# A change to a kernel

A Trainium2 kernel in Tile. Each change is traced through the code before it is run; then its result is given, and at the end why.

## The inputs

From the reference program:

~~~python
kernel_name = 'mk_conv_attn_hybrid_d2_conv_nchw256_1e4387'
~~~

The reference program's inputs, by name, type and shape:

~~~text
x: float32 [4, 256, 64, 64]
L0_conv_w_off: float32 [27, 256, 3, 3]
L0_conv_b_off: float32 [27]
L0_conv_w_conv: float32 [256, 256, 3, 3]
L1_attn_gamma: float32 [256]
L1_attn_beta: float32 [256]
L1_attn_Wq: float32 [256, 256]
L1_attn_Wk: float32 [256, 256]
L1_attn_Wv: float32 [256, 256]
L1_attn_Wg: float32 [256, 256]
L1_attn_bg: float32 [256]
L1_attn_Wo: float32 [256, 256]
L1_attn_bo: float32 [256]
L1_ffn_router_w: float32 [8, 256]
L1_ffn_w1: float32 [8, 256, 256]
L1_ffn_b1: float32 [8, 256]
L1_ffn_w2: float32 [8, 256, 256]
L1_ffn_b2: float32 [8, 256]
~~~

## The kernel

This version passes the check below. Parts that the changes do not touch are left out, as marked.

~~~python
import math
from contextlib import ExitStack
import concourse.bass as bass
import concourse.tile as tile
from concourse import mybir
from concourse.masks import make_identity
from concourse._compat import with_exitstack
F32 = mybir.dt.float32
I32 = mybir.dt.int32
AF = mybir.ActivationFunctionType
ALU = mybir.AluOpType
AX = mybir.AxisListType
PSUM = bass.MemoryType.PSUM
DRAM = bass.MemoryType.DRAM
P = 128
B, C, H, W = 4, 256, 64, 64
HW = H * W
NCH = C // P
K2 = 9
NR = HW // P
# ... lines 21 to 24 left out
NE = 8
BLK = 512
NT = BLK // P
RB = BLK // W
STEPS = NR * K2
NGB = 8
AHEAD = NGB + 1
LOAD_AHEAD = 6
FIRST = 32
PERIOD = 22
# ... lines 35 to 44 stand in the diff
def conv_attn_moe_kernel(
    ctx: ExitStack,
    tc: tile.TileContext,
    x: bass.AP,
    w_off: bass.AP,
    b_off: bass.AP,
    w_conv: bass.AP,
    gamma: bass.AP,
    beta: bass.AP,
    wq: bass.AP,
    wk: bass.AP,
    wv: bass.AP,
    wg: bass.AP,
    bg: bass.AP,
    wo: bass.AP,
    bo: bass.AP,
    router_w: bass.AP,
    w1: bass.AP,
    b1: bass.AP,
    w2: bass.AP,
    b2: bass.AP,
    out: bass.AP,
):
    nc = tc.nc
    V, S, T, G = nc.vector, nc.scalar, nc.tensor, nc.gpsimd
    const = ctx.enter_context(tc.tile_pool(name="const", bufs=1))
    dram = ctx.enter_context(tc.tile_pool(name="dram", bufs=1, space=DRAM))
    ident = const.tile([P, P], F32, name="ident")
# ... lines 73 to 75 left out
    def block_diagonal(pool, name, size, value):
# ... lines 77 to 79 left out
        G.affine_select(
            out=mv, in_=mv, compare_op=ALU.is_ge, fill=0.0, base=0,
            pattern=[[-size, P // size], [0, size]], channel_multiplier=1,
        )
        G.affine_select(
            out=mv, in_=mv, compare_op=ALU.is_ge, fill=0.0, base=size - 1,
            pattern=[[size, P // size], [0, size]], channel_multiplier=-1,
# ... lines 87 to 90 left out
        with nc.allow_non_contiguous_dma(reason="a small vector, one element per partition"):
# ... lines 92 to 96 left out
    def load_weight(pool, ap, name):
        t = pool.tile([P, NCH, ap.shape[1]], F32, name=name)
        nc.sync.dma_start(t, ap.rearrange("(ch p) o -> p ch o", p=P))
        return t
    issued = []
    def in_turn(ins, others):
        for other in others:
            tc.add_manual_dep(
                ins.ins, other.ins.name,
                mybir.DependencyInfo(mybir.DependencyClass.NoSync, mybir.DependencyReason.DATA),
                reason="order of issue",
            )
# ... lines 109 to 117 left out
    def layernorm(pool, dst, src, name, twice=False):
# ... lines 119 to 130 left out
    t1 = [
        [dram.tile([BLK, C], F32, name=f"t1_{b}_{j}") for j in range(NBLK)]
        for b in range(B)
    ]
    with ExitStack() as actx:
# ... lines 136 to 143 left out
        ps_tp = actx.enter_context(tc.tile_pool(name="ps_tp", bufs=4, space=PSUM))
        ps_om = actx.enter_context(tc.tile_pool(name="ps_om", bufs=2, space=PSUM))
# ... lines 146 to 161 left out
        for ch in range(NCH):
# ... lines 163 to 201 left out
        def pieces(b):
# ... lines 203 to 216 left out
            def group_of(src):
                pm.append(ps_om.tile([P, NCH], F32, name=f"pm{b}_{len(pm)}", tag="om"))
# ... lines 219 to 224 left out
            def shift():
                V.scalar_tensor_tensor(nb, gm, -1.0, rs, ALU.mult, ALU.mult)
# ... lines 227 to 243 left out
            def block(q):
# ... lines 245 to 247 left out
                def norm(ch):
# ... lines 249 to 256 left out
                    S.activation(
                        t["xs"][:, ch, lo - y0 : hi - y0], xrv[:, ch, lo:hi], AF.Identity,
                        bias=nb[:, ch : ch + 1], scale=rs[:, ch : ch + 1],
                    )
                def turn(i):
                    xc = t["xs"][:, :, 1 : RB + 1].rearrange("p ch y x -> p ch (y x)")
                    t["tp"] = ps_tp.tile([P, C], F32, name=f"tpx{b}_{q}_{i}", tag="tp")
# ... lines 264 to 294 left out
                def shifted(kj):
                    ps = slice(kj * QUAD, (kj + 1) * QUAD)
                    to = slice(max(0, 1 - kj), W - max(0, kj - 1))
# ... lines 298 to 312 left out
                at = n + q * PERIOD
# ... lines 314 to 337 left out
            def placed():
                V.tensor_tensor(
                    tmp("pos", "pos"),
                    om[:, :, : 2 * K2].rearrange("p r (k two) -> p two r k", two=2),
                    grid, ALU.add,
                )
# ... lines 344 to 411 left out
        def turned(n):
            s = ss.pop(n)
            tps[n] = ps_tp.tile([P, C], F32, name=f"tps{n}", tag="tp")
            for ch in range(NCH):
                T.transpose(
                    tps[n][:, ch * P : (ch + 1) * P], s[:, ch * P : (ch + 1) * P], ident
                )
# ... lines 419 to 447 left out
        order = {nc.vector.engine, nc.scalar.engine, nc.tensor.engine, nc.gpsimd.engine}
        with tc.manual_schedule(engines=order):
# ... lines 450 to 456 left out
            for n in range(total + 2):
                b, at = divmod(n + LOAD_AHEAD, STEPS)
# ... lines 459 to 479 left out
    state = [
        [state_pool.tile([P, BLK * C // P], F32, name=f"st{b}_{j}") for j in range(NBLK)]
        for b in range(B)
# ... lines 483 to 485 left out
    def token_major(b, j):
        return state[b][j].rearrange("p (t c) -> p t c", c=C)
    def transpose_in(psum_pool, src, name):
        for ch in range(NCH):
            tp = psum_pool.tile([P, BLK], F32, name=f"{name}_{ch}", tag="tp")
            for i in range(NT):
                T.transpose(
                    tp[:, i * P : (i + 1) * P], src[:, i, ch * P : (ch + 1) * P], ident
                )
            yield ch, tp
    att_pool = ctx.enter_context(tc.tile_pool(name="att", bufs=1))
    att = att_pool.tile([P, NCH, B, B], F32, name="att")
    def project(psum_pool, w, src, ch, name):
        ps = psum_pool.tile([P, BLK], F32, name=name, tag="mm")
        for ci in range(NCH):
            T.matmul(
                ps, w[:, ci, ch * P : (ch + 1) * P], src[:, ci, :],
# ... lines 503 to 508 stand in the diff
        bs = bctx.enter_context(tc.tile_pool(name="b_s", bufs=2))
        bqk = bctx.enter_context(tc.tile_pool(name="b_qk", bufs=2 * B + 3))
        ps_tp = bctx.enter_context(tc.tile_pool(name="ps_tpb", bufs=3, space=PSUM))
        ps_mm = bctx.enter_context(tc.tile_pool(name="ps_mmb", bufs=4, space=PSUM))
# ... lines 513 to 518 stand in the diff
            for b in range(B):
                t = bt.tile([P, NT, C], F32, name=f"bt{b}_{j}", tag="t")
                nc.sync.dma_start(t, t1[b][j].rearrange("(t p) c -> p t c", p=P))
                layernorm(bs, t, t, f"l1_{b}_{j}", twice=True)
                mn = channel_major(b, j)
                for ch, tp in transpose_in(ps_tp, t, f"tpb{b}_{j}"):
                    S.activation(
                        mn[:, ch, :], tp, AF.Identity,
                        scale=gamma_c[:, ch : ch + 1], bias=beta_c[:, ch : ch + 1],
                    )
                q = bqk.tile([P, NCH, BLK], F32, name=f"q{b}_{j}", tag="qk")
                k = bqk.tile([P, NCH, BLK], F32, name=f"k{b}_{j}", tag="qk")
                for w, dst, n in ((wq_sb, q, "q"), (wk_sb, k, "k")):
                    for ch in range(NCH):
                        S.copy(dst[:, ch, :], project(ps_mm, w, mn, ch, f"p{n}{b}_{j}_{ch}"))
                qs.append(q)
                ks.append(k)
            for s_ in range(B):
                for t_ in range(B):
                    for ch in range(NCH):
                        junk = bs.tile([P, BLK], F32, name=f"junk{s_}{t_}{ch}_{j}", tag="junk")
                        V.scalar_tensor_tensor(
                            junk, qs[s_][:, ch, :], 1.0, ks[t_][:, ch, :],
                            ALU.mult, ALU.mult,
                            accum_out=parts[:, ch, s_ * B + t_, j : j + 1],
                        )
        per_ch = bw.tile([P, NCH, B * B], F32, name="per_ch")
        V.tensor_reduce(per_ch, parts, AX.X, ALU.add)
        pl = ps_mm.tile([P, NCH * B * B], F32, name="pl", tag="mm")
        T.matmul(pl, head_sum, per_ch.rearrange("p ch n -> p (ch n)"), start=True, stop=True)
        rows = NCH * B
        lg = bw.tile([P, rows, B], F32, name="lg")
        V.tensor_scalar(lg, pl.rearrange("p (r t) -> p r t", t=B), ATT_SCALE, None, ALU.mult)
        mx = bw.tile([P, rows], F32, name="mx")
        V.tensor_reduce(mx, lg, AX.X, ALU.max)
        V.tensor_tensor(
            lg, lg, mx.unsqueeze(2).to_broadcast([P, rows, B]), ALU.subtract
        )
        S.activation(lg, lg, AF.Exp)
        V.tensor_reduce(mx, lg, AX.X, ALU.add)
        V.reciprocal(mx, mx)
        V.tensor_tensor(
# ... lines 561 to 568 stand in the diff
    G.iota(rank_i, pattern=[[-1, NE]], base=NE, channel_multiplier=0)
    rank = route_pool.tile([P, NE], F32, name="rank")
    V.tensor_copy(rank, rank_i)
    base0_i = route_pool.tile([P, NE], I32, name="base0_i")
    G.iota(base0_i, pattern=[[CAP, NE]], base=0, channel_multiplier=0)
    base0 = route_pool.tile([P, NE], F32, name="base0")
# ... lines 575 to 588 stand in the diff
    place_i = route_pool.tile([P, NT], I32, name="place_i")
    G.iota(place_i, pattern=[[1, NT]], base=0, channel_multiplier=NT)
# ... lines 591 to 596 stand in the diff
        return ap.unsqueeze(1).to_broadcast([P, NG, NE])
    def first_max(pool, lg, name, which):
        m = pool.tile([P, NG], F32, name=f"m{which}_{name}", tag=f"top_m{which}")
        V.tensor_reduce(m, lg, AX.X, ALU.max)
        oh = pool.tile([P, NG, NE], F32, name=f"oh{which}_{name}", tag=f"top_oh{which}", bufs=1)
        V.tensor_tensor(oh, lg, over_experts(m), ALU.is_equal)
        V.tensor_tensor(oh, oh, over_tiles(rank), ALU.mult)
        mr = pool.tile([P, NG], F32, name=f"mr{which}_{name}", tag=f"top_mr{which}")
# ... lines 605 to 626 stand in the diff
                    os_[j, s_] = bt.tile(
                        [P, NCH, BLK], F32, name=f"mix{s_}_{j}", tag="o", bufs=B
                    )
            for ch in range(NCH):
                pv = project(ps_mm, wv_sb, channel_major(t_, j), ch, f"pv{t_}_{j}_{ch}")
                for s_ in range(B):
                    o, a = os_[j, s_][:, ch, :], att[:, ch, s_, t_ : t_ + 1]
                    if t_ == 0:
                        S.activation(o, pv, AF.Copy, scale=a)
                    else:
                        V.scalar_tensor_tensor(o, pv, a, o, ALU.mult, ALU.add)
        def gate(j, b):
            g = gs[j, b] = bt.tile([P, NCH, BLK], F32, name=f"gate{b}_{j}", tag="g")
            for ch in range(NCH):
                S.activation(
                    g[:, ch, :],
# ... lines 643 to 657 stand in the diff
                V.tensor_tensor(o[:, ch, :], o[:, ch, :], g[:, ch, :], ALU.mult)
        def output(j, b):
            o = os_.pop((j, b))
            for i in range(0, NT, 2):
                po = ps_mm.tile([P, 2, C], F32, name=f"po{b}_{j}_{i}", tag="mm")
                pos_[j, b, i] = po
                for n in range(2):
                    for ch in range(NCH):
                        T.matmul(
# ... lines 667 to 669 left out
        def added(j, b):
            t2 = token_major(b, j)
            for i in range(0, NT, 2):
                V.tensor_tensor(
                    t2[:, i : i + 2, :], pos_.pop((j, b, i)), ts.pop((j, b, i)), ALU.add
                )
        def stats(j, b):
            t2 = token_major(b, j)
            st = bs.tile([P, NT, V.BN_STATS_DIM], F32, name=f"l3st{b}_{j}", tag="ln_st")
            mv = bs.tile([P, NT, V.BN_AGGR_DIM], F32, name=f"l3mv{b}_{j}", tag="ln_mv")
            for i in range(NT):
                V.bn_stats(st[:, i, :], t2[:, i, :])
                V.bn_aggr(mv[:, i, :], st[:, i, :])
            r = rstd_of(bs, mv[:, :, 1], NT, f"l3_{b}_{j}")
            in_turn(issued[-1], scattered)
            scattered.clear()
            lns[j, b] = r, mv
        def shift(j, b):
            r, mv = lns[j, b]
            nb = bs.tile([P, NT], F32, name=f"l3nb{b}_{j}", tag="ln_nb")
            V.scalar_tensor_tensor(nb, mv[:, :, 0], -1.0, r, ALU.mult, ALU.mult)
# ... lines 691 to 697 stand in the diff
            r, nb = lns.pop((j, b))
            for i in range(NT):
                S.activation(
                    u[:, i, :C], t2[:, i, :], AF.Identity,
# ... lines 702 to 708 stand in the diff
            uT = uTs.pop((j, b))
            pr = ps_s.tile([NE, BLK], F32, name=f"pr{b}_{j}", tag="small")
            for ch in range(NCH):
                T.matmul(
                    pr, rw_sb[:, ch, :], uT[:, ch, :], start=(ch == 0), stop=(ch == NCH - 1),
                )
            lTs[j, b] = bs.tile([NE, BLK], F32, name=f"lT{b}_{j}", tag="lT", bufs=1)
            S.copy(lTs[j, b], pr)
        def logits_back(j, b):
            lT = lTs.pop((j, b))
            if b == 0:
                pls[j] = ps_s.tile([P, NG, NE], F32, name=f"pl{j}", tag="pl")
            for i in range(NT):
                T.transpose(
                    pls[j][:, b * NT + i, :], lT[:, i * P : (i + 1) * P], ident[:NE, :NE]
                )
        picked = {}
        def pick(j):
            lg = bs.tile([P, NG, NE], F32, name=f"lg{j}", tag="lg", bufs=1)
            V.tensor_copy(lg, pls.pop(j))
            m1, oh1, mr1 = first_max(bs, lg, f"{j}", 1)
            V.scalar_tensor_tensor(lg, oh1, -3.0e38, lg, ALU.mult, ALU.add)
            m2, oh2, _ = first_max(bs, lg, f"{j}", 2)
            dl = bs.tile([P, NG], F32, name=f"dl{j}", tag="dl")
            V.tensor_tensor(dl, m1, m2, ALU.subtract)
            S.activation(gates[:, j, 0], dl, AF.Sigmoid)
            S.activation(gates[:, j, 1], dl, AF.Sigmoid, scale=-1.0)
            for b in range(B):
                S.copy(us[j, b][:, :, C + 1], mr1[:, b * NT : (b + 1) * NT])
            c = bs.tile([P, NE, NG], F32, name=f"c{j}", tag="c", bufs=1)
            V.tensor_tensor(c.rearrange("p e n -> p n e"), oh1, oh2, ALU.add)
            upto = bs.tile([P, NE, NG], F32, name=f"upto{j}", tag="upto", bufs=1)
            V.tensor_tensor_scan(
                upto.rearrange("p e n -> p (e n)"),
                same_expert.rearrange("p e n -> p (e n)"),
                c.rearrange("p e n -> p (e n)"), 0.0, ALU.mult, ALU.add,
            )
            picked[j] = c, upto, oh1, oh2
        def count(j):
            c, upto, oh1, oh2 = picked[j]
            pp = ps_s.tile([P, NE * NG + NE], F32, name=f"pp{j}", tag="small")
            of_tiles = pp[:, : NE * NG]
            T.matmul(of_tiles, ones, upto.rearrange("p e n -> p (e n)"), start=True, stop=False)
            T.matmul(
                of_tiles, not_earlier, c.rearrange("p e n -> p (e n)"), start=False, stop=True
            )
            T.matmul(pp[:, NE * NG :], ones, upto[:, :, NG - 1], start=True, stop=True)
            picked[j] = pp, oh1, oh2
        waiting = []
# ... lines 758 to 764 stand in the diff
                ALU.add,
            )
            after = bs.tile([P, NE], F32, name=f"base{j}", tag="base")
            V.tensor_tensor(after, pp[:, NE * NG :], base, ALU.add)
            bases[j] = after
            slots = bs.tile([P, 2, NG], I32, name=f"slots{j}", tag="slots")
            for k, oh in enumerate((oh1, oh2)):
                V.tensor_tensor(oh, oh, pos, ALU.mult)
# ... lines 773 to 784 stand in the diff
                in_turn(s, issued[-1:])
                scattered.append(s)
                tc.declare_no_dep(s.ins, group="scatter", reason="disjoint rows")
                tc.add_to_no_dep_group("scatter", s.ins)
        def block(j):
            now, last = j < NBLK, j > 0
            if last:
# ... lines 792 to 804 stand in the diff
                logits_back(j - 1, 2)
            if now:
                value(j, 2)
            if last:
                logits(j - 1, 3)
            if now:
                gate(j, 0)
            if last:
                logits_back(j - 1, 3)
# ... lines 814 to 818 left out
                output(j, 0)
            if last:
                pick(j - 1)
            if now:
                gate(j, 2)
            if last:
                count(j - 1)
            if now:
                added(j, 0)
# ... lines 828 to 833 stand in the diff
                scatter(4)
                shift(j, 0)
                normed(j, 0)
                gate(j, 3)
                added(j, 1)
# ... lines 839 to 846 stand in the diff
                normed(j, 1)
                output(j, 3)
                added(j, 2)
                stats(j, 2)
# ... lines 851 to 857 stand in the diff
                normed(j, 2)
# ... lines 859 to 1034 stand in the diff
    from concourse.bass_utils import run_bass_kernel_spmd
    a = {n: np.asarray(v) for n, v in inputs.items()}
    laid = {
        "x": a["x"],
        "w_off": a["L0_conv_w_off"].transpose(1, 2, 3, 0).reshape(C, K2, NOFF),
        "b_off": a["L0_conv_b_off"],
        "w_conv": a["L0_conv_w_conv"].transpose(1, 2, 3, 0).reshape(C, K2, C),
        "gamma": a["L1_attn_gamma"],
        "beta": a["L1_attn_beta"],
        "wq": a["L1_attn_Wq"],
# ... lines 1045 to 1050 left out
        "router_w": a["L1_ffn_router_w"].T,
        "w1": a["L1_ffn_w1"],
        "b1": a["L1_ffn_b1"].T,
        "w2": a["L1_ffn_w2"],
# ... lines 1055 to 1058 left out
    for name, v in laid.items():
        v = np.ascontiguousarray(v)
        arrays[f"in_{name}"] = v
        args.append(
            nc.dram_tensor(f"in_{name}", v.shape, mybir.dt.from_np(v.dtype), kind="ExternalInput").ap()
        )
    args.append(nc.dram_tensor("out_0", (B, C, H, W), F32, kind="ExternalOutput").ap())
# ... lines 1066 to 1069 left out
~~~

## The check

Each version is built for the chip and then run in the instruction-level simulator with its race detector on. The run must end, and the outputs must be finite and agree with the reference within bounds. A version can fail by a data race, a semaphore race, a deadlock, NaN or inf, wrong values, a read of memory that it has not written, or a refusal by the build. The simulator fills memory that was never written with NaN and refuses most reads of bytes that still belong to an earlier tile. Tile gives a tile its slot at its first write; tiles of one tag take their slots in the order in which the code first writes them, while other ready work may be reordered; a deadlock over slots is found when the kernel is built. The race detector takes semaphore waits and drains, with what follows from them, as order. Queue order serves between TensorE's matmuls and transposes, except in the row-tile case below; on another engine it does not order a compute instruction's write after an earlier compute instruction's read, whatever the distance. It also counts as data races, when nothing orders them, two engines on one PSUM bank and 32-partition quadrant, reads included; two matmuls from different row tiles of one tiling mode into one bank and quadrant; and two Pool instructions in which different Q7 cores both read or both write the same 16 partitions, the cores being counted from each operand's start partition. A wait on an engine's compute instruction covers its earlier compute instructions. Most reads of SBUF or PSUM bytes last written under another tensor's name are refused, padding included.

## Change 1, to the kernel above

~~~diff
--- before.py
+++ after.py
@@ -35,10 +35,15 @@
 NBLK = HW // BLK
 GROUP = 8
 EPS = 1e-5
-TOK = B * HW
-CAP = TOK + BLK
-NTILE = (2 * TOK + NE * (BLK - 1)) // BLK
+HALVES = 2
+HB = NBLK // HALVES
+TOK = B * HB * BLK
+TB = 256
+NTB = TB // P
+CAP = TOK + TB
+NTILE = (2 * TOK + NE * (TB - 1)) // TB
 NG = B * NT
+WROW = 4 * C + 2 + C
 ROW = C + 4
 ATT_SCALE = 1.0 / math.sqrt(DHEAD) / math.sqrt(HW)
 @with_exitstack
@@ -503,6 +508,7 @@
                 start=(ci == 0), stop=(ci == NCH - 1),
             )
         return ps
+    experts = dram.tile([NE, P, WROW], F32, name="experts")
     with ExitStack() as bctx:
         bw = bctx.enter_context(tc.tile_pool(name="b_w", bufs=1))
         bt = bctx.enter_context(tc.tile_pool(name="b_t", bufs=3))
@@ -513,6 +519,20 @@
         wq_sb = load_weight(bw, wq, "wq_sb")
         wk_sb = load_weight(bw, wk, "wk_sb")
         head_sum = block_diagonal(bw, "head_sum", DHEAD, 1.0)
+        for e in range(NE):
+            for n, w in enumerate((w1, w2)):
+                nc.sync.dma_start(
+                    experts[e, :, n * 2 * C : (n + 1) * 2 * C].rearrange(
+                        "p (ch o) -> p ch o", ch=NCH
+                    ),
+                    w[e].rearrange("(ch p) o -> p ch o", p=P),
+                )
+            with nc.allow_non_contiguous_dma(reason="a small vector, one element per partition"):
+                nc.sync.dma_start(
+                    experts[e, :, 4 * C : 4 * C + 2],
+                    b1.rearrange("(ch p) e -> p ch e", p=P)[:, :, e],
+                )
+            nc.sync.dma_start(experts[e, :, 4 * C + 2 :], b2[e].partition_broadcast(P))
         parts = bw.tile([P, NCH, B * B, NBLK], F32, name="parts")
         for j in range(NBLK):
             qs, ks = [], []
@@ -561,8 +581,8 @@
             att.rearrange("p ch s t -> p (ch s) t"), lg,
             mx.unsqueeze(2).to_broadcast([P, rows, B]), ALU.mult,
         )
-    xs_rows = dram.tile([NE * CAP + BLK, ROW], F32, name="xs_rows")
-    ys_rows = dram.tile([2 * TOK, C], F32, name="ys_rows")
+    xs_rows = [dram.tile([NE * CAP + TB, ROW], F32, name=f"xs_rows{g}") for g in range(HALVES)]
+    ys_rows = [dram.tile([2 * TOK, C], F32, name=f"ys_rows{g}") for g in range(HALVES)]
     route_pool = ctx.enter_context(tc.tile_pool(name="route", bufs=1))
     gates = route_pool.tile([P, NBLK, 2, NG], F32, name="gates")
     rank_i = route_pool.tile([P, NE], I32, name="rank_i")
@@ -575,14 +595,12 @@
     V.tensor_copy(base0, base0_i)
     ones = route_pool.tile([P, P], F32, name="ones")
     G.memset(ones, 1.0)
-    earlier = route_pool.tile([P, P], F32, name="earlier")
-    G.memset(earlier, 1.0)
+    not_earlier = route_pool.tile([P, P], F32, name="not_earlier")
+    G.memset(not_earlier, -1.0)
     G.affine_select(
-        out=earlier, in_=earlier, compare_op=ALU.is_gt, fill=0.0, base=0,
-        pattern=[[1, P]], channel_multiplier=-1,
+        out=not_earlier, in_=not_earlier, compare_op=ALU.is_ge, fill=0.0, base=0,
+        pattern=[[-1, P]], channel_multiplier=1,
     )
-    not_earlier = route_pool.tile([P, P], F32, name="not_earlier")
-    V.tensor_tensor(not_earlier, earlier, ones, ALU.subtract)
     same_expert = route_pool.tile([P, NE, NG], F32, name="same_expert")
     G.memset(same_expert, 1.0)
     G.memset(same_expert[:, :, 0:1], 0.0)
@@ -591,6 +609,9 @@
     place = route_pool.tile([P, NT, ROW - C], F32, name="place")
     G.memset(place, 0.0)
     V.tensor_copy(place[:, :, 0], place_i)
+    no_row = route_pool.tile([P, ROW], F32, name="no_row")
+    G.memset(no_row, 0.0)
+    G.memset(no_row[:, C : C + 1], float(TOK))
     def over_experts(ap):
         return ap.unsqueeze(2).to_broadcast([P, NG, NE])
     def over_tiles(ap):
@@ -605,22 +626,21 @@
         V.tensor_reduce(mr, oh, AX.X, ALU.max)
         V.tensor_tensor(oh, oh, over_experts(mr), ALU.is_equal)
         return m, oh, mr
+    bu = ctx.enter_context(tc.tile_pool(name="d_u", bufs=B + 2))
+    bs = ctx.enter_context(tc.tile_pool(name="d_s", bufs=2))
+    ps_mm = ctx.enter_context(tc.tile_pool(name="ps_mmd", bufs=4, space=PSUM))
+    ps_tp = ctx.enter_context(tc.tile_pool(name="ps_tpd", bufs=2, space=PSUM))
+    ps_s = ctx.enter_context(tc.tile_pool(name="ps_sd", bufs=1, space=PSUM))
+    rw_sb = load_weight(route_pool, router_w, "rw_sb")
     with ExitStack() as bctx:
         bw = bctx.enter_context(tc.tile_pool(name="d_w", bufs=1))
         bt = bctx.enter_context(tc.tile_pool(name="d_t", bufs=2))
-        bu = bctx.enter_context(tc.tile_pool(name="d_u", bufs=B + 2))
-        bs = bctx.enter_context(tc.tile_pool(name="d_s", bufs=2))
-        ps_mm = bctx.enter_context(tc.tile_pool(name="ps_mmd", bufs=4, space=PSUM))
-        ps_tp = bctx.enter_context(tc.tile_pool(name="ps_tpd", bufs=2, space=PSUM))
-        ps_s = bctx.enter_context(tc.tile_pool(name="ps_sd", bufs=1, space=PSUM))
         wv_sb = load_weight(bw, wv, "wv_sb")
         wg_sb = load_weight(bw, wg, "wg_sb")
         wo_sb = load_weight(bw, wo, "wo_sb")
-        rw_sb = load_weight(bw, router_w, "rw_sb")
         bo_sb = bw.tile([P, C], F32, name="bo_sb")
         nc.sync.dma_start(bo_sb, bo.partition_broadcast(P))
         ts, gs, os_, pos_, lns, us, uTs, lTs, pls, bases = {}, {}, {}, {}, {}, {}, {}, {}, {}, {}
-        bases[-1] = base0
         def value(j, t_):
             if t_ == 0:
                 for s_ in range(B):
@@ -643,15 +663,12 @@
                     project(ps_mm, wg_sb, channel_major(b, j), ch, f"pg{b}_{j}_{ch}"),
                     AF.Sigmoid, bias=bg_c[:, ch : ch + 1],
                 )
-        def residual(j, b):
-            for i in range(0, NT, 2):
-                t = ts[j, b, i] = bt.tile(
-                    [P, 2, C], F32, name=f"dt{b}_{j}_{i}", tag="t", bufs=4
-                )
-                nc.sync.dma_start(
-                    t, t1[b][j][i * P : (i + 2) * P].rearrange("(t p) c -> p t c", p=P)
-                )
-                V.tensor_tensor(t, t, bo_sb.unsqueeze(1).to_broadcast([P, 2, C]), ALU.add)
+        def residual(j, b, i):
+            t = ts[j, b, i] = bt.tile([P, 2, C], F32, name=f"dt{b}_{j}_{i}", tag="t", bufs=3)
+            nc.sync.dma_start(
+                t, t1[b][j][i * P : (i + 2) * P].rearrange("(t p) c -> p t c", p=P)
+            )
+            V.tensor_tensor(t, t, bo_sb.unsqueeze(1).to_broadcast([P, 2, C]), ALU.add)
         def gated(j, b):
             o, g = os_[j, b], gs.pop((j, b))
             for ch in range(NCH):
@@ -691,7 +708,7 @@
             lns[j, b] = r, nb
             u = us[j, b] = bu.tile([P, NT, ROW], F32, name=f"u{b}_{j}", tag="u")
             V.tensor_scalar(
-                u[:, :, C:], place, float((b * NBLK + j) * BLK), None, ALU.add
+                u[:, :, C:], place, float((b * HB + j % HB) * BLK), None, ALU.add
             )
         def normed(j, b):
             t2, u = token_major(b, j), us[j, b]
@@ -702,7 +719,7 @@
                     bias=nb[:, i : i + 1], scale=r[:, i : i + 1],
                 )
         def turned(j, b):
-            uT = uTs[j, b] = bt.tile([P, NCH, BLK], F32, name=f"uT{b}_{j}", tag="uT", bufs=1)
+            uT = uTs[j, b] = bs.tile([P, NCH, BLK], F32, name=f"uT{b}_{j}", tag="uT", bufs=1)
             for ch, tp in transpose_in(ps_tp, us[j, b], f"tpu{b}_{j}"):
                 S.copy(uT[:, ch, :], tp)
         def logits(j, b):
@@ -758,7 +775,7 @@
         scattered = []
         def placed(j):
             pp, oh1, oh2 = picked.pop(j)
-            base = bases[j - 1]
+            base = bases[j - 1] if j % HB else base0
             pos = bs.tile([P, NG, NE], F32, name=f"pos{j}", tag="lg", bufs=1)
             V.tensor_tensor(
                 pos, pp[:, : NE * NG].rearrange("p (e n) -> p n e", n=NG), over_tiles(base),
@@ -773,12 +790,15 @@
                 row = bs.tile([P, NG], F32, name=f"row{j}_{k}", tag="row")
                 V.tensor_reduce(row, oh, AX.X, ALU.add)
                 V.tensor_copy(slots[:, k], row)
-            waiting.extend((us[j, n // NT], slots, n, k) for n in range(NG) for k in range(2))
+            waiting.extend(
+                (us[j, n // NT], slots, n, k, xs_rows[j // HB])
+                for n in range(NG) for k in range(2)
+            )
         def scatter(most):
             for _ in range(min(most, len(waiting))):
-                u, slots, n, k = waiting.pop(0)
+                u, slots, n, k, rows_ = waiting.pop(0)
                 s = G.indirect_dma_start(
-                    out=xs_rows,
+                    out=rows_,
                     out_offset=bass.IndirectOffsetOnAxis(ap=slots[:, k, n : n + 1], axis=0),
                     in_=u[:, n % NT, :], in_offset=None,
                 )
@@ -792,13 +812,14 @@
                 turned(j - 1, 2)
             if now:
                 value(j, 0)
-                residual(j, 0)
+                residual(j, 0, 0)
+                residual(j, 0, 2)
             if last:
                 logits(j - 1, 2)
                 shift(j - 1, 3)
                 normed(j - 1, 3)
             if now:
-                residual(j, 1)
+                residual(j, 1, 0)
                 value(j, 1)
             if last:
                 turned(j - 1, 3)
@@ -828,6 +849,8 @@
                 stats(j, 0)
                 gated(j, 2)
                 output(j, 1)
+                residual(j, 1, 2)
+                residual(j, 2, 0)
             if last:
                 placed(j - 1)
             if now:
@@ -839,8 +862,9 @@
                 stats(j, 1)
                 scatter(4)
                 output(j, 2)
-                residual(j, 2)
                 gated(j, 3)
+                residual(j, 2, 2)
+                residual(j, 3, 0)
                 shift(j, 1)
                 turned(j, 0)
                 logits(j, 0)
@@ -851,7 +875,7 @@
                 scatter(8)
                 turned(j, 1)
                 logits_back(j, 0)
-                residual(j, 3)
+                residual(j, 3, 2)
                 logits(j, 1)
                 added(j, 3)
                 shift(j, 2)
@@ -859,176 +883,234 @@
                 stats(j, 3)
                 logits_back(j, 1)
             scatter(len(waiting))
+        plans = {}
+        def plan(g):
+            base = bases[(g + 1) * HB - 1]
+            ends = route_pool.tile([P, NE], I32, name=f"ends{g}")
+            V.tensor_copy(ends, base)
+            nt = route_pool.tile([P, NE], I32, name=f"nt{g}")
+            V.tensor_tensor(base, base, base0, ALU.subtract)
+            V.tensor_scalar(base, base, float(TB - 1), None, ALU.add)
+            V.tensor_copy(nt, base)
+            V.tensor_single_scalar(nt, nt, TB.bit_length() - 1, ALU.arith_shift_right)
+            ntf = route_pool.tile([P, NE], F32, name=f"ntf{g}")
+            V.tensor_copy(ntf, nt)
+            yield
+            cum = route_pool.tile([P, NE], F32, name=f"cum{g}")
+            V.tensor_copy(cum[:, 0:1], ntf[:, 0:1])
+            for e in range(1, NE):
+                V.tensor_tensor(
+                    cum[:, e : e + 1], cum[:, e - 1 : e], ntf[:, e : e + 1], ALU.add
+                )
+            yield
+            past = bs.tile([P, NCH, BLK], F32, name=f"past{g}", tag="uT", bufs=1)
+            past = past.rearrange("p ch n -> p (ch n)")[:, : NTILE * NE].rearrange(
+                "p (q e) -> p q e", e=NE
+            )
+            V.tensor_tensor(
+                past, tile_f.unsqueeze(2).to_broadcast([P, NTILE, NE]),
+                cum.unsqueeze(1).to_broadcast([P, NTILE, NE]), ALU.is_ge,
+            )
+            ef = bs.tile([P, NTILE], F32, name=f"ef{g}", tag="ef", bufs=1)
+            V.tensor_reduce(ef, past, AX.X, ALU.add)
+            yield
+            V.tensor_tensor(
+                past, past, ntf.unsqueeze(1).to_broadcast([P, NTILE, NE]), ALU.mult
+            )
+            off = bs.tile([P, NTILE], F32, name=f"off{g}", tag="off", bufs=1)
+            V.tensor_reduce(off, past, AX.X, ALU.add)
+            yield
+            V.tensor_tensor(off, tile_f, off, ALU.subtract)
+            V.tensor_scalar(off, off, float(TB), None, ALU.mult)
+            V.scalar_tensor_tensor(off, ef, float(CAP), off, ALU.mult, ALU.add)
+            V.tensor_scalar(off, off, float(NE * CAP), None, ALU.min)
+            V.tensor_scalar(ef, ef, float(NE - 1), None, ALU.min)
+            tile_row = route_pool.tile([P, NTILE], I32, name=f"tile_row{g}")
+            V.tensor_copy(tile_row, off)
+            yield
+            tile_e = route_pool.tile([P, NTILE], I32, name=f"tile_e{g}")
+            V.tensor_copy(tile_e, ef)
+            tile_rank = route_pool.tile([P, NTILE], F32, name=f"tile_rank{g}")
+            V.tensor_scalar(tile_rank, ef, -1.0, float(NE), ALU.mult, ALU.add)
+            plans[g] = ends, tile_row, tile_e, tile_rank
+        def fill(g):
+            for e in range(-1, NE):
+                end = NE * CAP
+                if e >= 0:
+                    end = nc.sync.value_load(
+                        plans[g][0][0:1, e : e + 1], min_val=e * CAP, max_val=e * CAP + TOK
+                    )
+                s = nc.sync.dma_start(
+                    xs_rows[g][bass.ds(end, TB)].rearrange("(p t) c -> p t c", p=P),
+                    no_row.unsqueeze(1).to_broadcast([P, NTB, ROW]),
+                )
+                tc.declare_no_dep(s.ins, group="scatter", reason="disjoint rows")
+                tc.add_to_no_dep_group("scatter", s.ins)
+        tile_i = route_pool.tile([P, NTILE], I32, name="tile_i")
+        G.iota(tile_i, pattern=[[1, NTILE]], base=0, channel_multiplier=0)
+        tile_f = route_pool.tile([P, NTILE], F32, name="tile_f")
+        V.tensor_copy(tile_f, tile_i)
         order = {nc.vector.engine, nc.scalar.engine, nc.tensor.engine}
-        with tc.manual_schedule(engines=order):
-            for j in range(NBLK + 1):
-                block(j)
-        base = bases[NBLK - 1]
-        ends = route_pool.tile([P, NE], I32, name="ends")
-        V.tensor_copy(ends, base)
-        V.tensor_tensor(base, base, base0, ALU.subtract)
-        nt = route_pool.tile([P, NE], I32, name="nt")
-        V.tensor_scalar(base, base, float(BLK - 1), None, ALU.add)
-        V.tensor_copy(nt, base)
-        V.tensor_single_scalar(nt, nt, BLK.bit_length() - 1, ALU.arith_shift_right)
-    plan = ctx.enter_context(tc.tile_pool(name="plan", bufs=1))
-    no_rows = plan.tile([P, NT, ROW], F32, name="no_rows")
-    G.memset(no_rows, 0.0)
-    V.tensor_scalar(no_rows[:, :, C], place_i, float(TOK), None, ALU.add)
-    ntf = plan.tile([P, NE], F32, name="ntf")
-    V.tensor_copy(ntf, nt)
-    cum = plan.tile([P, NE], F32, name="cum")
-    V.tensor_copy(cum[:, 0:1], ntf[:, 0:1])
-    for e in range(1, NE):
-        V.tensor_tensor(
-            cum[:, e : e + 1], cum[:, e - 1 : e], ntf[:, e : e + 1], ALU.add
-        )
-    tile_i = plan.tile([P, NTILE], I32, name="tile_i")
-    G.iota(tile_i, pattern=[[1, NTILE]], base=0, channel_multiplier=0)
-    tile_f = plan.tile([P, NTILE], F32, name="tile_f")
-    V.tensor_copy(tile_f, tile_i)
-    past = plan.tile([P, NTILE, NE], F32, name="past")
-    V.tensor_tensor(
-        past, tile_f.unsqueeze(2).to_broadcast([P, NTILE, NE]),
-        cum.unsqueeze(1).to_broadcast([P, NTILE, NE]), ALU.is_ge,
-    )
-    ef = plan.tile([P, NTILE], F32, name="ef")
-    V.tensor_reduce(ef, past, AX.X, ALU.add)
-    V.tensor_tensor(
-        past, past, ntf.unsqueeze(1).to_broadcast([P, NTILE, NE]), ALU.mult
-    )
-    off = plan.tile([P, NTILE], F32, name="off")
-    V.tensor_reduce(off, past, AX.X, ALU.add)
-    V.tensor_tensor(off, tile_f, off, ALU.subtract)
-    V.tensor_scalar(off, off, float(BLK), None, ALU.mult)
-    V.scalar_tensor_tensor(off, ef, float(CAP), off, ALU.mult, ALU.add)
-    V.tensor_scalar(off, off, float(NE * CAP), None, ALU.min)
-    V.tensor_scalar(ef, ef, float(NE - 1), None, ALU.min)
-    tile_row = plan.tile([P, NTILE], I32, name="tile_row")
-    V.tensor_copy(tile_row, off)
-    tile_e = plan.tile([P, NTILE], I32, name="tile_e")
-    V.tensor_copy(tile_e, ef)
-    tile_rank = plan.tile([P, NTILE], F32, name="tile_rank")
-    V.tensor_scalar(tile_rank, ef, -1.0, float(NE), ALU.mult, ALU.add)
-    mw = ctx.enter_context(tc.tile_pool(name="m_w", bufs=3))
-    mt = ctx.enter_context(tc.tile_pool(name="m_t", bufs=3))
-    ps_tp = ctx.enter_context(tc.tile_pool(name="ps_tpm", bufs=3, space=PSUM))
-    ps_h = ctx.enter_context(tc.tile_pool(name="ps_hm", bufs=2, space=PSUM))
-    ps_y = ctx.enter_context(tc.tile_pool(name="ps_ym", bufs=3, space=PSUM))
-    def fetch(q):
+        ctx.enter_context(tc.manual_schedule(engines=order))
+        for j in range(NBLK):
+            block(j)
+            if j == HB:
+                for _ in plan(0):
+                    pass
+                fill(0)
+    mctx = ctx.enter_context(ExitStack())
+    mw = mctx.enter_context(tc.tile_pool(name="m_w", bufs=3))
+    mt = mctx.enter_context(tc.tile_pool(name="m_t", bufs=3))
+    fetched, xTs, places = {}, {}, {}
+    def fetch(g, q):
+        _, tile_row, tile_e, _ = plans[g]
         e = nc.sync.value_load(tile_e[0:1, q : q + 1], min_val=0, max_val=NE - 1)
         row = nc.sync.value_load(tile_row[0:1, q : q + 1], min_val=0, max_val=NE * CAP)
-        xt = mt.tile([P, NT, ROW], F32, name=f"xt{q}", tag="xt", bufs=4)
+        xt = mt.tile([P, NTB, ROW], F32, name=f"xt{g}_{q}", tag="xt")
         nc.sync.dma_start(
-            xt, xs_rows[bass.ds(row, BLK)].rearrange("(p t) c -> p t c", p=P)
+            xt, xs_rows[g][bass.ds(row, TB)].rearrange("(p t) c -> p t c", p=P)
         )
-        w1_sb = mw.tile([P, NCH, C], F32, name=f"w1_{q}", tag="w1")
-        w2_sb = mw.tile([P, NCH, C], F32, name=f"w2_{q}", tag="w2")
-        for w, dst in ((w1, w1_sb), (w2, w2_sb)):
-            nc.sync.dma_start(
-                dst, w[bass.ds(e, 1)].rearrange("e (ch p) o -> p (e ch) o", p=P)
-            )
-        b1_sb = mw.tile([P, NCH, 1], F32, name=f"b1_{q}", tag="b1")
-        with nc.allow_non_contiguous_dma(reason="a small vector, one element per partition"):
-            nc.sync.dma_start(
-                b1_sb, b1.rearrange("(ch p) e -> p ch e", p=P)[:, :, bass.ds(e, 1)]
-            )
-        b2_sb = mw.tile([P, C], F32, name=f"b2_{q}", tag="b2")
-        nc.sync.dma_start(b2_sb, b2[bass.ds(e, 1)].to_broadcast([P, C]))
-        return xt, w1_sb, w2_sb, b1_sb, b2_sb
-    xTs, places = {}, {}
-    def turned_in(q):
-        xt = fetched[q][0]
-        xT = xTs[q] = mt.tile([P, NCH, BLK], F32, name=f"xT{q}", tag="xT", bufs=2)
-        for ch, tp in transpose_in(ps_tp, xt, f"tpx{q}"):
-            V.tensor_copy(xT[:, ch, :], tp)
-        second = mt.tile([P, NT], F32, name=f"second{q}", tag="second")
+        w = mw.tile([P, WROW], F32, name=f"w{g}_{q}", tag="w")
+        nc.sync.dma_start(w, experts[bass.ds(e, 1)].rearrange("e p w -> p (e w)"))
+        fetched[g, q] = xt, w
+    def turned_in(g, q):
+        xt = fetched[g, q][0]
+        tp = ps_tp.tile([P, NCH, TB], F32, name=f"tpx{g}_{q}", tag="tp")
+        for ch in range(NCH):
+            for i in range(NTB):
+                T.transpose(
+                    tp[:, ch, i * P : (i + 1) * P], xt[:, i, ch * P : (ch + 1) * P], ident
+                )
+        xTs[g, q] = mt.tile([P, NCH, TB], F32, name=f"xT{g}_{q}", tag="xT", bufs=2)
+        S.copy(xTs[g, q], tp)
+        second = mt.tile([P, NTB], F32, name=f"second{g}_{q}", tag="second")
         V.tensor_scalar(
-            second, xt[:, :, C + 1], tile_rank[:, q : q + 1], float(TOK),
+            second, xt[:, :, C + 1], plans[g][3][:, q : q + 1], float(TOK),
             ALU.not_equal, ALU.mult,
         )
-        to = places[q] = mt.tile([P, NT], I32, name=f"to{q}", tag="to", bufs=8)
+        to = places[g, q] = mt.tile([P, NTB], I32, name=f"to{g}_{q}", tag="to", bufs=8)
         V.tensor_tensor(to, second, xt[:, :, C], ALU.add)
-    def expert(q):
-        xt, w1_sb, w2_sb, b1_sb, b2_sb = fetched[q]
-        xT = xTs.pop(q)
-        hT = mt.tile([P, NCH, BLK], F32, name=f"hT{q}", tag="hT", bufs=2)
+    def expert(g, q, following):
+        xt, w = fetched.pop((g, q))
+        w1_sb = w[:, : 2 * C].rearrange("p (ch o) -> p ch o", ch=NCH)
+        w2_sb = w[:, 2 * C : 4 * C].rearrange("p (ch o) -> p ch o", ch=NCH)
+        b2_sb = w[:, 4 * C + 2 :]
+        xT = xTs.pop((g, q))
+        hT = mt.tile([P, NCH, TB], F32, name=f"hT{g}_{q}", tag="hT", bufs=2)
         for f in range(NCH):
-            ph = ps_h.tile([P, BLK], F32, name=f"ph{q}_{f}", tag="h")
+            ph = ps_mm.tile([P, TB], F32, name=f"ph{g}_{q}_{f}", tag="mm")
             for ch in range(NCH):
                 T.matmul(
                     ph, w1_sb[:, ch, f * P : (f + 1) * P], xT[:, ch, :],
                     start=(ch == 0), stop=(ch == NCH - 1),
                 )
-            S.activation(hT[:, f, :], ph, AF.Gelu, bias=b1_sb[:, f])
-        if q + 1 < NTILE:
-            turned_in(q + 1)
-        y = mt.tile([P, NT, C], F32, name=f"y{q}", tag="y", bufs=4)
-        for i in range(0, NT, 2):
-            py = ps_y.tile([P, 2, C], F32, name=f"py{q}_{i}", tag="y")
-            for n in range(2):
-                for f in range(NCH):
-                    T.matmul(
-                        py[:, n, :], hT[:, f, (i + n) * P : (i + n + 1) * P],
-                        w2_sb[:, f, :], start=(f == 0), stop=(f == NCH - 1),
-                    )
-            V.tensor_tensor(
-                y[:, i : i + 2, :], py, b2_sb.unsqueeze(1).to_broadcast([P, 2, C]), ALU.add
-            )
-            V.tensor_tensor(
-                y[:, i : i + 2, :], y[:, i : i + 2, :], xt[:, i : i + 2, :C], ALU.add
-            )
-        to = places.pop(q)
-        for i in range(NT):
+            S.activation(hT[:, f, :], ph, AF.Gelu, bias=w[:, 4 * C + f : 4 * C + f + 1])
+        if following:
+            turned_in(*following)
+        py = ps_mm.tile([P, NTB, C], F32, name=f"py{g}_{q}", tag="mm")
+        for n in range(NTB):
+            for f in range(NCH):
+                T.matmul(
+                    py[:, n, :], hT[:, f, n * P : (n + 1) * P],
+                    w2_sb[:, f, :], start=(f == 0), stop=(f == NCH - 1),
+                )
+        y = mt.tile([P, NTB, C], F32, name=f"y{g}_{q}", tag="y", bufs=4)
+        V.tensor_tensor(y, py, b2_sb.unsqueeze(1).to_broadcast([P, NTB, C]), ALU.add)
+        V.tensor_tensor(y, y, xt[:, :, :C], ALU.add)
+        to = places.pop((g, q))
+        for i in range(NTB):
             s = G.indirect_dma_start(
-                out=ys_rows,
+                out=ys_rows[g],
                 out_offset=bass.IndirectOffsetOnAxis(ap=to[:, i : i + 1], axis=0),
                 in_=y[:, i, :], in_offset=None,
                 bounds_check=2 * TOK - 1, oob_is_err=False,
             )
+            in_turn(s, scattered)
             tc.declare_no_dep(s.ins, group="results", reason="disjoint rows")
             tc.add_to_no_dep_group("results", s.ins)
-    for e in range(NE + 1):
-        end = NE * CAP
-        if e < NE:
-            end = nc.sync.value_load(
-                ends[0:1, e : e + 1], min_val=e * CAP, max_val=e * CAP + TOK
-            )
-        s = nc.sync.dma_start(
-            xs_rows[bass.ds(end, BLK)].rearrange("(p t) c -> p t c", p=P), no_rows
+        scattered.clear()
+        issued.append(s)
+    def results(g, n):
+        j, b = divmod(n, B)
+        yv = ys_rows[g].rearrange("(k b j p t) c -> k b j p t c", k=2, b=B, j=HB, p=P)
+        for k in range(2):
+            yk = bu.tile([P, NT, ROW], F32, name=f"yk{g}_{n}_{k}", tag="u")
+            yks[g, n, k] = yk.rearrange("p t c -> p (t c)")[:, : NT * C].rearrange(
+                "p (t c) -> p t c", c=C
+            )
+            nc.sync.dma_start(yks[g, n, k], yv[k, b, j])
+    def weighed(g, n, k):
+        j, b = divmod(n, B)
+        r, yk = token_major(b, g * HB + j), yks.pop((g, n, k))
+        for i in range(NT):
+            m = b * NT + i
+            V.scalar_tensor_tensor(
+                r[:, i, :], yk[:, i, :], gates[:, g * HB + j, k, m : m + 1], r[:, i, :],
+                ALU.mult, ALU.add,
+            )
+    def leaving(g, n):
+        j, b = divmod(n, B)
+        oT = bu.tile([P, NT, ROW], F32, name=f"oT{g}_{n}", tag="u")
+        oT = oT.rearrange("p t c -> p (t c)")[:, : NCH * BLK].rearrange(
+            "p (ch n) -> p ch n", ch=NCH
         )
-        tc.declare_no_dep(s.ins, group="scatter", reason="disjoint rows")
-        tc.add_to_no_dep_group("scatter", s.ins)
-    order = {nc.vector.engine, nc.scalar.engine, nc.tensor.engine, nc.sync.engine}
-    with tc.manual_schedule(engines=order):
-        fetched = [fetch(q) for q in range(2)]
-        turned_in(0)
-        for q in range(NTILE):
-            if q + 2 < NTILE:
-                fetched.append(fetch(q + 2))
-            expert(q)
-    yv = ys_rows.rearrange("(k b j p t) c -> k b j p t c", k=2, b=B, j=NBLK, p=P)
-    for j in range(NBLK):
-        for b in range(B):
-            r = token_major(b, j)
-            for k in range(2):
-                yk = mt.tile([P, NT, C], F32, name=f"yk{b}_{j}_{k}", tag="y", bufs=4)
-                nc.sync.dma_start(yk, yv[k, b, j])
-                for i in range(NT):
-                    n = b * NT + i
-                    V.scalar_tensor_tensor(
-                        r[:, i, :], yk[:, i, :], gates[:, j, k, n : n + 1], r[:, i, :],
-                        ALU.mult, ALU.add,
-                    )
-            oT = mt.tile([P, NCH, BLK], F32, name=f"oT{b}_{j}", tag="hT", bufs=2)
-            for ch, tp in transpose_in(ps_tp, r, f"tpo{b}_{j}"):
-                S.copy(oT[:, ch, :], tp)
-            nc.sync.dma_start(
-                out[b].rearrange("(ch p) h w -> p ch (h w)", p=P)[
-                    :, :, j * BLK : (j + 1) * BLK
-                ],
-                oT,
-            )
+        for ch, tp in transpose_in(ps_tp, token_major(b, g * HB + j), f"tpo{g}_{n}"):
+            S.copy(oT[:, ch, :], tp)
+        oTs[g, n] = oT
+    def stored(g, n):
+        j, b = divmod(n, B)
+        first = (g * HB + j) * BLK
+        nc.sync.dma_start(
+            out[b].rearrange("(ch p) h w -> p ch (h w)", p=P)[:, :, first : first + BLK],
+            oTs.pop((g, n)),
+        )
+    yks, oTs = {}, {}
+    tiles = [(g, q) for g in range(HALVES) for q in range(NTILE)]
+    last = NBLK - 1
+    between = {
+        0: lambda: turned(last, 2),
+        1: lambda: (shift(last, 3), normed(last, 3), logits(last, 2)),
+        2: lambda: (logits_back(last, 2), turned(last, 3)),
+        3: lambda: logits(last, 3),
+        4: lambda: logits_back(last, 3),
+        5: lambda: pick(last),
+        7: lambda: count(last),
+        8: lambda: placed(last),
+    }
+    planning = []
+    for n in range(12, 18):
+        between[n] = lambda n=n: (planning or planning.append(plan(1)), next(planning[0], None))
+    between[48] = lambda: fill(1)
+    AFTER = NTILE + 5
+    for n in range(HB * B):
+        at = AFTER + 4 * n
+        for when, fn in (
+            (at, lambda n=n: results(0, n)),
+            (at + 2, lambda n=n: weighed(0, n, 0)),
+            (at + 3, lambda n=n: weighed(0, n, 1)),
+            (at + 4, lambda n=n: leaving(0, n)),
+            (at + 5, lambda n=n: stored(0, n)),
+        ):
+            before = between.get(when)
+            between[when] = (lambda a=before, f=fn: (a(), f())) if before else fn
+    with tc.manual_schedule(engines={nc.sync.engine}):
+        fetch(*tiles[0])
+        fetch(*tiles[1])
+        turned_in(*tiles[0])
+        for n, (g, q) in enumerate(tiles):
+            if n + 2 < len(tiles):
+                fetch(*tiles[n + 2])
+            expert(g, q, tiles[n + 1] if n + 1 < len(tiles) else None)
+            between.pop(n, lambda: None)()
+            scatter(2)
+        for n in sorted(between):
+            between[n]()
+        for n in range(HB * B):
+            results(1, n)
+            weighed(1, n, 0)
+            weighed(1, n, 1)
+            leaving(1, n)
+            stored(1, n)
 def kernel(**inputs):
     import numpy as np
     import concourse.bacc as bacc
~~~

### Trace

1. The hunks in order, without judgement.
 - Constants: HALVES=2, HB=4, TOK=4·4·512=8192, TB=256, NTB=2, CAP=8448, NTILE=(16384+2040)//256=71, WROW=1282.
 - A DRAM tile `experts`, filled by sync DMAs in the B phase.
 - `xs_rows` and `ys_rows` become lists, one tile per half.
 - `not_earlier` is built directly and `no_row` is added.
 - `bu`, `bs`, `ps_mm`, `ps_tp`, `ps_s` and `rw_sb` outlive the D phase.
 - `residual` works on half a block, tag `t` with 3 slots.
 - Row numbers use `j % HB`; uT moves to `bs`; `placed` restarts from `base0`.
 - Scatter entries carry their destination.
 - `plan`/`fill` per half; the expert loop runs 142 tiles of 256 rows, with tail work placed through `between`.

2. `not_earlier`: the old value was 1 where f-p>0, minus 1, so 0 for f>p and -1 for p>=f. The new one keeps -1 where p-f>=0 and fills 0 elsewhere. The matrices are equal.

3. `experts`. Are all 1282 columns written? w1 takes 0..511, w2 512..1023, b1 1024..1025, b2 1026..1281. `w[e]` as `(ch p) o` gives [128,2,256], matching the destination view. `b1` is laid out as (C, NE), so `[:, :, e]` is [128,2]. All of it is DRAM to DRAM, under the tile's name, before `fetch`. The read `rearrange("e p w -> p (e w)")` merges a dimension of size 1 and stride 164096 with w. The address is unambiguous since e has count 1; whether the library accepts that merge is not printed. A small risk stays open.

4. Row indices. u column C is `(b*HB + j%HB)*512 + place`, with place 0..511, so at most 15·512+511=8191. `yv` splits 16384 as k=2, b=4, j=4, p=128, t=4: the same order. `second` adds 8192 if the row is not the first choice. Padding rows carry C=8192 and C+1=0; `tile_rank` is 1..8, so not equal, giving 16384 > 16383, which the bounds check drops. Every real row of both choices is written once.

5. Plan arithmetic. Counts sum to 16384, and rounding eight experts up to 256 needs at most 71 tiles. For q past the end, ef=8 and off=8·8448+(q-total)·256, clamped to 67584; ef is clamped to 7. `fill` writes 67584..67839 for e=-1, exactly the last TB rows. For an expert it writes [end, end+256), at most (e+1)·CAP, so it overlaps no neighbour and covers the tile's tail. The shift is `bit_length()-1`=8. `past` uses 568 of 1024 floats. `bases[3]` is altered in place, but `placed(4)` takes `base0`, so nothing reads it later.

6. When is each half ready? `placed(3)` runs in `block(4)` and the final `scatter(len(waiting))` flushes it; `plan(0)` and `fill(0)` follow. For half 1, `placed(7)` is at n=8 and adds 32 entries; two per tile empties them by n=23. `plan(1)` has five yields, thus six segments, at n=12..17. `fill(1)` is at 48; `fetch(1,0)` is called at n=69. Scatters and fills are exempt only from one another; fetch is in no group, so it depends on them all.

7. Last block's pieces. Block 7 leaves turned 2, logits 2 and 3, shift and normed 3, turned 3, logits_back 2 and 3, pick, count and placed. `between` has turned(2) at 0, shift/normed(3) and logits(2) at 1, logits_back(2) and turned(3) at 2, logits(3) at 3, back at 4, pick 5, count 7, placed 8. With one lT slot, logits(3) follows back(2). With one uT slot, turned(3) follows logits(2), and `past` at n=14 follows all. No function touches the closed pools `bw` or `bt`: `turned` uses `bs` and `rw_sb` is in `route_pool`.

8. Does tag `t` with 3 slots lock up? (0,0),(0,2),(1,0) fill it; `added(j,0)` frees two before (1,2),(2,0); `added(j,1)` frees two before (2,2),(3,0); `added(j,2)` frees two before (3,2). The next block begins after `added(j,3)`. At most three are ever needed, so the Vector order closes it.

9. Expert loop slots. At n, fetch n+2 joins n and n+1: three xt and three w, with n-1 last read by its y addition, earlier in code. xT and hT have two each. y has four, freed by result scatters. `in_turn(s, scattered)` and `in_turn(s, issued[-1:])` both point to earlier instructions, so the Pool order has no cycle.

10. Tail. `results(0,0)` is at 76, after the last half-0 expert at n=70, so its read follows every recorded writer of `ys_rows[0]`. The last `stored(0,15)` falls at 76+60+5=141, the last n. Tag `u` has six slots: two yk and one oT per step, the seventh tile reusing a yk whose reads are long placed. At a shared n the lambda runs `leaving(n-1)` then `results(n)`, a consistent order. Only the written 1024 of 1040 floats are read.

11. PSUM: 4 (`mm`) + 2 (`tp`) + 1 (`small`) + 1 (`pl`) = 8 banks. `tpx` and `py` are 2·256·4=2048 bytes, one bank. No matmul group is interleaved with another in its bank: in `py` group n=0 completes before n=1 starts, and clearing the bits leaves the data, as the Trainium skill's PSUM page states.

12. SBUF in the expert phase, bytes per partition. State 32·4096=131072; `u` 6·4160=24960; w 3·5152=15456; `m_t` 6240+4096+96+4096+8192+256=22976. Route: 1024+128+512+512+512+32+64+1056+64+256+2304=6464. `bs`: uT 4096, lT 2048, five 512-byte tiles 2560, ef and off 576, small tags about 1660, about 10940. Sum about 211870, plus att 128 and ident 512: about 212510 against about 212,800 (about 208 KiB, the Trainium skill's SBUF page). About 300 bytes remain for a few constant columns at 32 bytes each. The total of `const` cannot be formed from the printed lines. The D phase holds 7168+16384+8192+6144=37888 in place of 38432, so it is 544 smaller. The figure is close, yet printed lines do not exceed the limit.

13. A second `manual_schedule` for sync is nested in the first. If it adds, all four engines keep code order, shown free of cycles above; if it replaces, data dependencies still hold. Sync in code order: fetch(n+2) waits for expert n-1, fill(1) for the copy to `ends` at 12, results(0,0) for scatters through 70; none waits on later sync work.

14. Weighing. No order or value fault was found. The riskiest new access is the dynamic read of `xs_rows[1]` from n=69, closed by `between[48]` and scatters drained at n=23. The remaining doubts are build-time: tight space, the size-1 merge and the nested schedule. The forecast is a pass, with a build refusal as the likeliest alternative.

Verdict before the run: it passes the check (chance of passing: 77 in 100).

### Result

The version passed the check.

## Why change 1 passed

A near version deadlocked:

~~~text
DeadlockException: Deadlock detected!
Tile dt1_0_2_23109 (needed by I-23110, InstDMACopy from kernel.py::671) is waiting for a slot of tag 't' of pool 'd_t' (bufs=3); all of that tag's slots are held by dt0_0_0_23100, dt0_0_2_23103, dt1_0_0_23106.
Tile pg0_0_0_23141 (needed by I-23142, InstMatmult from kernel.py::506) is waiting for a slot of tag 'mm' of pool 'ps_mmd' (bufs=4); all of that tag's slots are held by pv1_0_0_23112, pv1_0_1_23119, pv2_0_0_23126, pv2_0_1_23133.
If the tiles on a line above must be live at the same time, raise bufs= for their tag or give some of them another tag.
  line 1147, in kernel: with tile.TileContext(nc) as tc:
~~~

From that version to this one:

~~~diff
--- before.py
+++ after.py
@@ -664,13 +664,10 @@
                     AF.Sigmoid, bias=bg_c[:, ch : ch + 1],
                 )
-        def residual(j, b):
-            for i in range(0, NT, 2):
-                t = ts[j, b, i] = bt.tile(
-                    [P, 2, C], F32, name=f"dt{b}_{j}_{i}", tag="t", bufs=3
-                )
-                nc.sync.dma_start(
-                    t, t1[b][j][i * P : (i + 2) * P].rearrange("(t p) c -> p t c", p=P)
-                )
-                V.tensor_tensor(t, t, bo_sb.unsqueeze(1).to_broadcast([P, 2, C]), ALU.add)
+        def residual(j, b, i):
+            t = ts[j, b, i] = bt.tile([P, 2, C], F32, name=f"dt{b}_{j}_{i}", tag="t", bufs=3)
+            nc.sync.dma_start(
+                t, t1[b][j][i * P : (i + 2) * P].rearrange("(t p) c -> p t c", p=P)
+            )
+            V.tensor_tensor(t, t, bo_sb.unsqueeze(1).to_broadcast([P, 2, C]), ALU.add)
         def gated(j, b):
             o, g = os_[j, b], gs.pop((j, b))
@@ -816,5 +813,6 @@
             if now:
                 value(j, 0)
-                residual(j, 0)
+                residual(j, 0, 0)
+                residual(j, 0, 2)
             if last:
                 logits(j - 1, 2)
@@ -822,5 +820,5 @@
                 normed(j - 1, 3)
             if now:
-                residual(j, 1)
+                residual(j, 1, 0)
                 value(j, 1)
             if last:
@@ -852,4 +850,6 @@
                 gated(j, 2)
                 output(j, 1)
+                residual(j, 1, 2)
+                residual(j, 2, 0)
             if last:
                 placed(j - 1)
@@ -863,6 +863,7 @@
                 scatter(4)
                 output(j, 2)
-                residual(j, 2)
                 gated(j, 3)
+                residual(j, 2, 2)
+                residual(j, 3, 0)
                 shift(j, 1)
                 turned(j, 0)
@@ -875,5 +876,5 @@
                 turned(j, 1)
                 logits_back(j, 0)
-                residual(j, 3)
+                residual(j, 3, 2)
                 logits(j, 1)
                 added(j, 3)
~~~

The tight place is tag `t`, cut from four slots to `bufs=3`. A slot comes back only when `added(j, b)` has read the tile, and Vector keeps code order under `manual_schedule`. So no fourth `t` tile may be written before `added(j, 0)`.

Here `residual(j, 0, 0)`, `residual(j, 0, 2)` and `residual(j, 1, 0)` fill three slots. `added(j, 0)` frees two before `residual(j, 1, 2)` and `residual(j, 2, 0)`. `added(j, 1)` frees two before the next pair, and `added(j, 2)` does so before `residual(j, 3, 2)`.

The near version's `residual(j, 1)` made both halves at once. Its message shows `dt1_0_2` waiting while `dt0_0_0`, `dt0_0_2` and `dt1_0_0` hold every slot. The bias add on `dt1_0_2` stands on Vector ahead of `added(j, 0)`, which would free `dt0_0_0` and `dt0_0_2`.

The `mm` line follows from this. `value(j, 1)` and `value(j, 2)` are read by Vector behind the stuck add, so `pv1` and `pv2` hold all four slots and `pg0_0_0` waits.

The rule comes from the message and the code order. The kernel before the change had `bufs=4` for the same four early tiles.

On a chip. No chip run of this version is shown, and a pass in the simulator leaves that open.

The trace in hindsight. The forecast was right. Step 8 decided it: three `t` tiles are held at most, with each pair released before the next is written. The recount agrees on 71 tiles, 568 floats, fetch(1,0) at n=69, `stored(0, 15)` at 141, 8 banks, 22976 and 6464 bytes, and 544 bytes less in the D phase.

Step 12's "about 1660" for small tags and its `const` total rest partly on left-out lines. Steps 3 and 13 left the size-1 merge and the nested schedule to the builder. The pass settles all three as accepted by the build, without giving the exact space left.

To carry over. When a tag loses a slot under a manual schedule, list its first writes and releasing reads in code order, and check that no write needing a slot, and no instruction that depends on such a write, precedes, on the ordered engine, the read that frees it.
